# A change to a kernel

A Trainium2 kernel in raw Bass. Each change is traced through the code before it is run; then its result is given, and at the end why.

## The inputs

From the reference program:

~~~python
kernel_name = 'mk_seq_preln_d4_jaxref_r8_8fc7a2'
~~~

The reference program's inputs, by name, type and shape:

~~~text
L0_attn_x: float32 [4, 512, 128]
L0_attn_g1: float32 [128]
L0_attn_b1: float32 [128]
L0_attn_Wqkv_a: float32 [128, 384]
L0_attn_bqkv_a: float32 [384]
L0_attn_Wp_a: float32 [128, 128]
L0_attn_bp_a: float32 [128]
L0_attn_Wqkv_s: float32 [128, 384]
L0_attn_bqkv_s: float32 [384]
L0_attn_Wo_s: float32 [128, 128]
L0_attn_bo_s: float32 [128]
L0_attn_Wo: float32 [128, 128]
L0_attn_bo: float32 [128]
L0_attn_gm: float32 [128]
L0_attn_bm: float32 [128]
L0_attn_W1: float32 [128, 512]
L0_attn_b1m: float32 [512]
L0_attn_W2: float32 [512, 128]
L0_attn_b2m: float32 [128]
L0_ffn_gate_w: float32 [8, 128]
L0_ffn_experts_gate_up: float32 [8, 352, 128]
L0_ffn_experts_down: float32 [8, 128, 176]
L0_ffn_shared_gate_w: float32 [352, 128]
L0_ffn_shared_up_w: float32 [352, 128]
L0_ffn_shared_down_w: float32 [128, 352]
L0_ffn_shared_expert_gate_w: float32 [1, 128]
L1_attn_ln_g: float32 [128]
L1_attn_ln_b: float32 [128]
L1_attn_qkv_w: float32 [384, 128]
L1_attn_qkv_b: float32 [384]
L1_attn_gate_w: float32 [128, 128]
L1_attn_gate_b: float32 [128]
L1_attn_proj_w: float32 [128, 128]
L1_attn_proj_b: float32 [128]
L1_ffn_gate_w: float32 [16, 128]
L1_ffn_gate_bias: float32 [16]
L1_ffn_Wg: float32 [16, 64, 128]
L1_ffn_Wu: float32 [16, 64, 128]
L1_ffn_Wd: float32 [16, 128, 64]
L1_ffn_Ws_g: float32 [128, 128]
L1_ffn_Ws_u: float32 [128, 128]
L1_ffn_Ws_d: float32 [128, 128]
L2_attn_ln_w: float32 [128]
L2_attn_ln_b: float32 [128]
L2_attn_Wi: float32 [64, 128]
L2_attn_bi: float32 [64]
L2_attn_Wf: float32 [64, 128]
L2_attn_bf: float32 [64]
L2_attn_Wz: float32 [64, 128]
L2_attn_bz: float32 [64]
L2_attn_Wo: float32 [64, 128]
L2_attn_bo: float32 [64]
L2_attn_Wp: float32 [128, 64]
L2_attn_bp: float32 [128]
L2_ffn_W_fc: float32 [512, 128]
L2_ffn_W_proj: float32 [128, 512]
L3_attn_wq: float32 [128, 128]
L3_attn_bq: float32 [128]
L3_attn_wk: float32 [128, 128]
L3_attn_bk: float32 [128]
L3_attn_wv: float32 [128, 128]
L3_attn_bv: float32 [128]
L3_attn_wo: float32 [128, 128]
L3_attn_bo: float32 [128]
L3_ffn_router_w: float32 [128, 8]
L3_ffn_router_b: float32 [8]
L3_ffn_w1: float32 [8, 128, 512]
L3_ffn_b1: float32 [8, 512]
L3_ffn_gate: float32 [8, 512]
L3_ffn_w2: float32 [8, 512, 128]
L3_ffn_b2: float32 [8, 128]
L3_ffn_sw1: float32 [128, 256]
L3_ffn_sb1: float32 [256]
L3_ffn_sgate: float32 [256]
L3_ffn_sw2: float32 [256, 128]
L3_ffn_sb2: float32 [128]
L3_ffn_shared_weight: float32 []
L3_ffn_ln_g: float32 [128]
L3_ffn_ln_b: float32 [128]
~~~

## The kernel

This version passes the check below. Parts that the changes do not touch are left out, as marked.

~~~python
from contextlib import ExitStack
import numpy as np
import concourse.bass as bass
from concourse import mybir
F32 = mybir.dt.float32
BF16 = mybir.dt.bfloat16
ALU = mybir.AluOpType
ACT = mybir.ActivationFunctionType
AX = mybir.AxisListType
P = 128
B, L, D, H = 2, 512, 128, 16
E = D // H
NT = B * L // P
TPB = L // P
TOK = B * L
PASSES = 2
HALF = 512
VW = 32
PICK = 4 * E + 4
GROUPS = H // 4
SCALE = float(E) ** -0.5
NEG = -1e30
EPS = 1e-5
SPIKE_STEPS = 5
Q_PARTS = (0, 0, 1, 1, 0, 2)
K_PARTS = (0, 1, 0, 1, 2, 0)
STACK = 96
M_ROW = 96
MOE = {"L0": dict(blocks=14, experts=8, table=9, topk=2, glu=True),
# ... lines 30 to 168 left out
    n0 = MOE["L0"]["blocks"] * P
    gu = g["L0_ffn_experts_gate_up"]
    gate = padded(np.concatenate([gu[:, :176].reshape(-1, D), g["L0_ffn_shared_gate_w"]], 0).T, n0)
# ... lines 172 to 175 left out
    gate = np.concatenate([g["L1_ffn_Wg"].reshape(-1, D), g["L1_ffn_Ws_g"]], 0).T
# ... lines 177 to 199 left out
    last = (n - 1) // 4
# ... lines 201 to 205 left out
def program(nc, T, at, shapes, stop=99):
    with ExitStack() as ctx, ExitStack() as ctx_loop:
        def sb(name, shape, dt=F32):
            return ctx.enter_context(nc.sbuf_tensor(name, shape, dt))
        sems = {}
        def S(name):
            if name not in sems:
                sems[name] = phase["sems"].enter_context(nc.semaphore(name.replace(".", "_")))
            return sems[name]
        ONCE = {n: ctx.enter_context(nc.semaphore(n)) for n in
                ("rows_in", "cf_in", "cb_in", "ones_in", "wall_L0", "wall_L1", "wall_L2", "wall_L3",
                 "zero_in", "v_ready", "half_ready", "stack_zero", "q_zero")}
        PS = ctx.enter_context(nc.psum_tensor("PS", [P, 8, 512], F32))
        X = sb("X", [P, NT, D])
        A = sb("A", [P, NT, D])
        A2 = sb("A2", [P, NT, D])
        AT = sb("AT", [P, TOK])
        NTT = sb("NTT", [P, TOK])
        T0 = sb("T0", [P, TOK])
        T1 = sb("T1", [P, TOK])
        T2 = sb("T2", [P, TOK])
        T3 = sb("T3", [P, TOK])
        OT = sb("OT", [P, TOK])
        QS = sb("QS", [P, H, TOK], BF16)
        KS = sb("KS", [P, H, TOK], BF16)
        V = sb("V", [P, NT, H, VW])
        BIG = sb("BIG", [P, GROUPS, TOK])
        PR = sb("PR", [P, 8, 512])
# ... lines 234 to 243 left out
        GM = sb("GM", [P, NT])
# ... lines 245 to 247 left out
        small = sb("small", [P, 8, NT])
        MX = sb("MX", [P, 2, 16])
        MXR = sb("MXR", [P, 2, 16])
        MP = sb("MP", [P, 2, 4, 3, 4], BF16)
        MR = sb("MR", [48, 512], BF16)
        CW = sb("CW", [P, NT, 17])
        CWR = sb("CWR", [P, NT, 17])
        CP = sb("CP", [P, NT, 3, 17], BF16)
        b1g = sb("b1g", [P, 34, 2])
        GB = sb("GB", [P, PER_EXPERT, 2])
        CE = sb("CE", [P, NT])
        zero = sb("zero", [1, 512], BF16)
        vec = sb("vec", [P, 4])
        def parts_of(which, i):
            n = 3 * which + i
            return BIG[:, n // 2, :].bitcast(BF16)[:, (n % 2) * TOK:(n % 2 + 1) * TOK]
        def w(layer, name, a=0, b=None):
            o, n, r = at[layer][name]
            return WALL[layer][0:r, o + a:o + (n if b is None else b)]
        def cf(name, a=0, b=None):
            o, n, r = at["cf"][name]
            return CF[:, o + a:o + (n if b is None else b)]
        def cb(name):
            o, n, r = at["cb"][name]
            return CB[:, o:o + n]
# ... lines 273 to 277 left out
        def half(h):
            return slice(HALF * h, HALF * (h + 1))
        def tile(t):
            return slice(P * t, P * (t + 1))
        def bank(i, n=1):
            return PS[:, i, :] if n == 1 else PS[:, i:i + n, :].rearrange("p a b -> p (a b)")
        def tok(buf):
            return buf[:, :].rearrange("p (t d) -> p t d", t=NT)
        def flat(buf):
            return buf[:, :, :].rearrange("p t d -> p (t d)")
        with nc.Block() as once:
            @once.sync
            def _(sp):
# ... lines 291 to 300 left out
            def _(v):
                v.memset(QS[:, :, :].rearrange("p h t -> p (h t)").bitcast(F32), 0.0).then_inc(ONCE["q_zero"], 1)
            @once.gpsimd
            def _(g):
# ... lines 305 to 307 left out
                g.memset(V[:, :, :, :], 0.0).then_inc(ONCE["v_ready"], 1)
                g.wait_ge(ONCE["v_ready"], 1)
                g.memset(V[:, :, :, E], 1.0).then_inc(ONCE["v_ready"], 1)
        NORMS = {
# ... lines 312 to 315 left out
            "n1f": (X, False, [(A, AT, None)]),
            "n2": (X, True, [(A2, NTT, (w("L2", "ln_w"), w("L2", "ln_b")))]),
            "n2f": (X, False, [(A, AT, None)]),
# ... lines 319 to 325 stand in the diff
                if before:
                    before(hf)
                for t in range(TPB * hf, TPB * (hf + 1)):
                    v.bn_stats(stats[:, t, :], src[:, t, :]).then_inc(S("norm_stats"), 1)
                v.wait_ge(S("norm_stats"), NT * NORM_AT[k] + TPB * (hf + 1))
                for t in range(TPB * hf, TPB * (hf + 1)):
                    v.bn_aggr(moments[:, t, :], stats[:, t, :]).then_inc(S("norm_moments"), 1)
            def normed(dst, rstd, signal):
                for t in range(NT):
                    if t % TPB == 0:
                        v.wait_ge(S("norm_rstd"), 2 * NORM_AT[k] + t // TPB + 1)
                    v.tensor_scalar(dst[:, t, :], src[:, t, :], moments[:, t, 0:1], small[:, rstd, t:t + 1],
                                    ALU.subtract, ALU.mult).then_inc(S(k + signal), 1)
            if k == "n0":
                normed(A2, 5, "_second")
                normed(A, 1, "_first")
            else:
                if not second or len(turns) == 2:
# ... lines 344 to 355 stand in the diff
                    chain(g.tensor_scalar(small[:, 0, ts], var, EPS, None, ALU.add))
                if NORMS[k][1]:
                    chain(g.tensor_scalar(small[:, 4, ts], var, 1.0 + EPS, EPS * EPS, ALU.mult, ALU.add))
                if first:
                    last = g.tensor_tensor(small[:, 1, ts], small[:, 0, ts], small[:, 7, ts], ALU.pow)
                if NORMS[k][1]:
                    last = g.tensor_tensor(small[:, 5, ts], small[:, 4, ts], small[:, 7, ts], ALU.pow)
                last.then_inc(S("norm_rstd"), 1)
        def tensor_norm(pe, k):
            for s, (src, _, affine) in enumerate(NORMS[k][2]):
                for hf in range(2):
# ... lines 367 to 492 stand in the diff
        def score_1(pe, a, n):
            pl = plan(a)
            G, u = divmod(n, pl["units"])
# ... lines 496 to 498 left out
            if a == "a":
                first = G % TPB == 0
                pe.matmul(bank(b), cb("ident"), cb("mask_q0" if first else "mask_q"), start=True, stop=True, skip_group_check=True)
                for j in range(2):
                    h = 2 * u + j
                    lo = 1 if first else 0
                    last = pe.matmul(PS[:, b, 256 * j + 128 * lo:256 * (j + 1)], QS[0:STACK, h, tile(G)],
                                     KS[0:STACK, h, P * (G - 1 + lo):P * (G + 1)], start=False, stop=True,
                                     skip_group_check=True)
# ... lines 508 to 513 left out
        def max_1(v, a, n):
            pl = plan(a)
# ... lines 516 to 523 left out
        def max_parts(v, a, G, link):
            pl = plan(a)
# ... lines 526 to 528 left out
            m, left = MX[:, G % 2, :], MXR[:, G % 2, :]
# ... lines 530 to 532 left out
            else:
                m, left = (y.rearrange("p (t h) -> p t h", t=4) for y in (m, left))
# ... lines 535 to 549 left out
                    last = pe.transpose(out[0:12, tile(t)], mp[:, 12 * t:12 * (t + 1)], cb("ident"))
# ... lines 551 to 567 left out
        def score_2(pe, a, n):
            pl = plan(a)
# ... lines 570 to 590 left out
        def exp_2(act, a, n):
            pl = plan(a)
# ... lines 593 to 596 left out
        def values(pe, a, i):
            pl = plan(a)
# ... lines 599 to 614 left out
            else:
                bt, g = divmod(G, GROUPS)
                for j in range(4):
                    last = pe.matmul(PS[32 * j:32 * j + 32, 6, :], V[:, TPB * bt + k, 4 * g + j, :],
                                     PR[:, (i * per + j) % 8, :], start=(k == 0), stop=(k == 3),
                                     tile_position=(0, 32 * j))
            last.then_inc(S(a + ".pv"), 1)
# ... lines 622 to 627 stand in the diff
                bt, g = divmod(G, GROUPS)
                i = act.activation(BIG[:, g, half(bt)], bank(6), ACT.Copy)
            i.then_inc(S(a + ".out"), 1)
        def steps(a):
            pl = plan(a)
            n, u = 8 * pl["units"], pl["units"]
            for s in range(-pl["lead"], n):
                one = s + pl["lead"]
                turn = one // u - 1 if one % u == 2 and one >= u and one // u <= 8 else None
# ... lines 637 to 646 stand in the diff
                    turn_max(pe, a, turn)
                if s >= 0:
# ... lines 649 to 652 left out
        def scalar_softmax(act, a):
            pl = plan(a)
# ... lines 655 to 662 left out
        def vector_softmax(v, a, link):
            pl = plan(a)
            for n in range(8 * pl["units"]):
                max_1(v, a, n)
# ... lines 667 to 682 stand in the diff
                    h = 4 * g + j
                    last = pe.matmul(PS[:, i % 2, tile(j)], KS[0:STACK, h, tile(n)], QS[0:STACK, h, tile(n)],
# ... lines 685 to 710 left out
            for n in range(NT):
                if n % TPB < TPB - 1:
                    state(n)
                for g in range(GROUPS):
                    i = GROUPS * n + g + 1
                    if i < GROUPS * NT:
                        products(*divmod(i, GROUPS))
                    through(n, g)
        def vector_linear(v, a):
# ... lines 720 to 726 stand in the diff
                if n % TPB < TPB - 1:
                    v.wait_ge(S(a + ".state"), n - n // TPB + 1)
                    if n >= 1:
                        v.wait_ge(S(a + ".pv"), GROUPS * n)
                    v.tensor_tensor(SM[:, (n + 1) % 2, :], bank(4), cf("block"), ALU.mult
                                    ).then_inc(S(a + ".state_in"), 1)
                for g in range(GROUPS):
# ... lines 734 to 737 left out
                    v.tensor_tensor(PR[:, i % 4, :].rearrange("p (j q) -> p j q", j=4),
# ... lines 739 to 745 stand in the diff
                               ACT.Copy).then_inc(S(a + ".out"), 1)
        def tensor_gather(pe, a):
            pe.wait_ge(S(a + ".out"), 8)
            for hf in range(2):
                for t in range(TPB):
                    for g in range(GROUPS):
                        last = pe.matmul(PS[:, 2 * hf + t // 2, (t % 2) * 4 * PICK + g * PICK:
                                            (t % 2) * 4 * PICK + (g + 1) * PICK],
                                         BIG[:, g, tile(TPB * hf + t)], cf("pick"), start=True, stop=True,
                                         skip_group_check=True)
# ... lines 756 to 759 left out
                    last = pe.transpose(PS[:, 4 + hf, tile(t)], T3[:, tile(TPB * hf + t)], cf("ident"))
# ... lines 761 to 778 left out
        def scalar_gather(act, a):
            for hf in range(2):
                act.wait_ge(S(a + ".ot_turned"), hf + 1)
                act.activation(OT[:, half(hf)], bank(4 + hf), ACT.Copy).then_inc(S(a + ".ot"), 1)
        def tensor_back(pe, name, bias, lhs, rhs, depth=1, ready=None):
            for hf in range(2):
# ... lines 785 to 788 left out
                for t in range(TPB):
                    for k in range(depth):
                        last = pe.matmul(PS[:, 4 + hf, tile(t)], lhs(k, TPB * hf + t), rhs(k, TPB * hf + t),
# ... lines 792 to 803 stand in the diff
            gu, dn, t3 = T["in" + m], T["down" + m], 3 * c["table"]
# ... lines 805 to 827 left out
        def tensor_router(pe, m):
# ... lines 829 to 835 stand in the diff
        def tensor_experts(pe, m):
            c = MOE[m]
            units, t3, E1 = 2 * c["blocks"], 3 * c["table"], c["table"]
            tensor_router(pe, m)
            for hf in range(2):
                pe.matmul(bank(6 if hf == 0 else 5), zero[:, 0:P], zero[:, :], start=True, stop=True,
                          skip_group_check=True)
# ... lines 843 to 851 left out
            def front(n, q):
                s = (q // 2) % 2
                hf = q % 2
                if q % 2 == 0:
                    if isinstance(n, int):
                        pe.wait_ge(S(f"{m}.gu{s}"), 32 * (n // 4 + 1))
                    else:
                        i4, _ = n_parts[0]
# ... lines 860 to 911 left out
        def vector_experts(v, m, link):
            c = MOE[m]
            def unit(n, q):
# ... lines 915 to 918 left out
                src = PR[:, 2 + s, :]
# ... lines 920 to 959 left out
                    last = pe.transpose(PS[0:E1, 2 + hf, tile(t)], CW[:, TPB * hf + t, 0:E1], cf("ident"))
# ... lines 961 to 1016 left out
        def rank_of(v, link, s, n, k, before, out, scratch, scratch2):
            G = s.shape[1]
# ... lines 1019 to 1049 left out
        def vector_route(v, m, link):
# ... lines 1051 to 1070 left out
                link(v.tensor_tensor(sfc, sc, w("L1", "router1_b").unsqueeze(1).to_broadcast([P, NT, 16]), ALU.add))
# ... lines 1072 to 1121 left out
            n3 = 3 * E1
            cp = CPV(m).rearrange("p t (a e) -> p t a e", a=3)
            cw, left = CW[:, :, 0:E1], CWR[:, :, 0:E1]
# ... lines 1125 to 1139 left out
        def vector_add_experts(v, m, link, hf):
            v.wait_ge(S(m + ".down"), 2 * MOE[m]["blocks"] - 1 + hf)
            ts = slice(TPB * hf, TPB * (hf + 1))
# ... lines 1143 to 1153 left out
        def end_phase():
            phase["block"].close()
            numbers = sorted(x.num for x in sems.values())
            assert numbers == list(range(numbers[0], numbers[0] + len(numbers)))
# ... lines 1158 to 1163 stand in the diff
            sp.dma_start(flat(X), T["x"][bass.ds(pass_ * P, P), :]).then_inc(S("x_in"), 16)
            sync_stacks(sp, "a")
# ... lines 1166 to 1174 left out
        def _(g):
            chain = Link(g, S("gpsimd_chain"))
# ... lines 1177 to 1181 left out
        def _(act):
# ... lines 1183 to 1192 left out
            for m in range(4):
                for hf in range(2):
                    act.wait_ge(S("mlp.up"), 2 * m + hf + 1)
                    act.activation(BIG[:, m, half(hf)], bank((2 * m + hf) % 4), ACT.Gelu,
                                   bias=w("L0", "b1m", m, m + 1)).then_inc(S("mlp.gelu"), 1)
# ... lines 1198 to 1212 left out
        def _(v):
# ... lines 1214 to 1216 left out
            v.wait_ge(ONCE["cf_in"], 16)
# ... lines 1218 to 1222 left out
            link(v.tensor_scalar(flat(A2), bank(6, 2), w("L0", "bp_a"), None, ALU.add))
            vector_qk(v, "s", link)
            vector_linear(v, "s")
            vector_gather(v, "s", link)
# ... lines 1227 to 1236 stand in the diff
                v.wait_ge(ONCE["wall_L1"], 16)
                vector_norm(v, "n1", lambda hf: vector_add_experts(v, "L0", link, hf))
                vector_qk(v, "l", link)
# ... lines 1240 to 1246 stand in the diff
                    vector_add_experts(v, "L1", link, hf)
        @block.tensor
        def _(pe):
            pe.wait_ge(ONCE["cf_in"], 16)
            pe.wait_ge(ONCE["zero_in"], 1)
            tensor_norm(pe, "n0")
# ... lines 1253 to 1262 left out
            for hf in range(2):
                pe.wait_ge(S("s.ot"), hf + 1)
                pe.matmul(bank(6 + hf), w("L0", "Wo_s"), OT[:, half(hf)], start=True, stop=True
                          ).then_inc(S("s.proj"), 1)
# ... lines 1267 to 1273 stand in the diff
                    if n >= 4:
                        pe.wait_ge(S("mlp.gelu"), n - 3)
                    pe.matmul(bank(n % 4), w("L0", "W1", P * m, P * (m + 1)), T2[:, half(hf)],
                              start=True, stop=True).then_inc(S("mlp.up"), 1)
            pe.wait_ge(S("mlp.gelu"), 8)
# ... lines 1279 to 1281 left out
                tensor_norm(pe, "n0f")
                tensor_experts(pe, "L0")
            if stop > 2:
                tensor_norm(pe, "n1")
# ... lines 1286 to 1291 left out
                tensor_norm(pe, "n1f")
                tensor_experts(pe, "L1")
# ... lines 1294 to 1296 left out
        def _(sp):
# ... lines 1298 to 1302 left out
            for hf in range(2):
                sp.wait_ge(S("x_final"), hf + 1)
                sp.dma_start(T["out"][bass.ds(pass_ * P, P), half(hf)], flat(X)[:, half(hf)]
                             ).then_inc(S("out_done"), 16)
            sp.wait_ge(S("out_done"), 32)
# ... lines 1308 to 1331 stand in the diff
                    g.wait_ge(S("y_moments"), TPB * (hf + 1))
                    chain(g.tensor_scalar(small[:, 0, ts], moments[:, ts, 1], EPS, None, ALU.add))
# ... lines 1334 to 1336 left out
        def _(act):
            link = Link(act, S("scalar_chain"))
            if stop > 4:
                act.wait_ge(ONCE["wall_L2"], 16)
# ... lines 1341 to 1345 left out
                act.activation(T2[:, :], T2[:, :], ACT.Exp).then_inc(S("g.exp"), 1)
                act.wait_ge(S("g.c"), 1)
                act.activation(T3[:, half(1)], T3[:, half(0)], ACT.Tanh).then_inc(S("g.tanh"), 1)
            if stop > 5:
                scalar_norm(act, "n2f")
                for m in range(4):
                    for hf in range(2):
                        n = 2 * m + hf
                        act.wait_ge(S("spk.up"), n + 1)
# ... lines 1355 to 1360 stand in the diff
                scalar_qk(act, "f")
                scalar_softmax(act, "f")
# ... lines 1363 to 1368 left out
        def _(v):
# ... lines 1370 to 1373 left out
            if stop > 4:
# ... lines 1375 to 1386 left out
                v.tensor_tensor(T2[:, half(1)], lf, ms[:, 1:513], ALU.subtract).then_inc(S("g.arg"), 1)
# ... lines 1388 to 1390 left out
                v.tensor_tensor_scan(T3[:, half(0)], T2[:, half(1)], T2[:, half(0)], 0.0, ALU.mult, ALU.add
                                     ).then_inc(S("g.c"), 1)
# ... lines 1393 to 1399 stand in the diff
                                           in1=PR[:, n % 4, :], op0=ALU.max, op1=ALU.mult
                                           ).then_inc(S("spk.h"), 1)
                def spikes(hf):
                    v.wait_ge(S("spk.back"), hf + 1)
                    y, u = bank(4 + hf), T3[:, half(hf)]
                    m = [T0[:, half(hf)], T1[:, half(hf)]]
                    v.tensor_scalar(m[0], y, -1.0, None, ALU.mult).then_inc(S("spk.step"), 1)
                    v.wait_ge(S("spk.step"), SPIKE_STEPS * hf + 1)
                    for step in range(1, SPIKE_STEPS):
                        old, new = m[(step - 1) % 2], m[step % 2]
# ... lines 1410 to 1423 stand in the diff
            if stop > 6:
                v.wait_ge(ONCE["wall_L3"], 16)
                vector_norm(v, "n3", spikes)
                vector_qk(v, "f", link)
# ... lines 1428 to 1434 stand in the diff
                vector_experts_3(v, link)
                y = tok(T0)
                for hf in range(2):
                    v.wait_ge(S("L3.mixed"), 2 * L3_EXPERTS + hf + 1)
# ... lines 1439 to 1443 left out
                for hf in range(2):
                    v.wait_ge(S("y_rstd"), hf + 1)
                    for t in range(TPB * hf, TPB * (hf + 1)):
                        v.tensor_scalar(y[:, t, :], y[:, t, :], moments[:, t, 0:1], small[:, 1, t:t + 1],
                                        ALU.subtract, ALU.mult).then_inc(S("y_normed"), 1)
                    v.wait_ge(S("y_normed"), TPB * (hf + 1))
                    ts = slice(TPB * hf, TPB * (hf + 1))
                    scale = w("L3", "ln_g3").unsqueeze(1).to_broadcast([P, TPB, D])
                    link(v.tensor_tensor(y[:, ts, :], y[:, ts, :], scale, ALU.mult))
                    v.tensor_tensor(X[:, ts, :], X[:, ts, :], y[:, ts, :], ALU.add).then_inc(S("x_final"), 1)
            else:
                v.memset(vec[:, 3:4], 0.0).then_inc(S("x_final"), 2)
        @block.tensor
# ... lines 1457 to 1463 stand in the diff
                                         start=True, stop=True, tile_position=(0, 64 * b))
                    last.then_inc(S("g.proj"), 1)
                pe.wait_ge(S("g.h"), 1)
                tensor_back(pe, "g.back", "bp", lambda k, t: OT[64 * (t // TPB):64 * (t // TPB) + 64, tile(t % TPB)],
# ... lines 1468 to 1474 stand in the diff
                        pe.wait_ge(S("spk.h"), n - 3)
                    pe.matmul(bank(n % 4), w("L2", "W_fc", P * m, P * (m + 1)), AT[:, half(hf)],
                              start=True, stop=True).then_inc(S("spk.up"), 1)
# ... lines 1478 to 1483 stand in the diff
                tensor_softmax(pe, "f")
                tensor_gather(pe, "f")
# ... lines 1486 to 1488 left out
                tensor_norm(pe, "n3f")
                tensor_experts_3(pe)
        end_phase()
class Link:
    def __init__(self, eng, sem):
        self.eng, self.sem, self.n = eng, sem, 0
# ... lines 1495 to 1499 left out
def kernel(**inputs):
# ... lines 1501 to 1504 left out
    T = {n: nc.dram_tensor("in_" + n, a.shape, mybir.dt.from_np(a.dtype), kind="ExternalInput").ap()
         for n, a in arrays.items()}
    T = {n: ap.bitcast(BF16) if arrays[n].dtype == np.uint16 else ap for n, ap in T.items()}
    T["out"] = nc.dram_tensor("out", (PASSES * P, NT * D), F32, kind="ExternalOutput").ap()
# ... lines 1509 to 1512 left out
~~~

## The check

Each version is built for the chip and then run in the instruction-level simulator with its race detector on. The run must end, and the outputs must be finite and agree with the reference within bounds. A version can fail by a data race, a semaphore race, a deadlock, NaN or inf, wrong values, a read of memory that it has not written, or a refusal by the build. The simulator fills memory that was never written with NaN and refuses most reads of bytes that still belong to an earlier tile. The race detector takes semaphore waits and drains, with what follows from them, as order. Queue order serves between TensorE's matmuls and transposes, except in the row-tile case below; on another engine it does not order a compute instruction's write after an earlier compute instruction's read, whatever the distance. It also counts as data races, when nothing orders them, two engines on one PSUM bank and 32-partition quadrant, reads included; two matmuls from different row tiles of one tiling mode into one bank and quadrant; and two Pool instructions in which different Q7 cores both read or both write the same 16 partitions, the cores being counted from each operand's start partition. A wait on an engine's compute instruction covers its earlier compute instructions. Most reads of SBUF or PSUM bytes last written under another tensor's name are refused, padding included.

## Change 1, to the kernel above

~~~diff
--- before.py
+++ after.py
@@ -319,7 +319,12 @@
             "n3": (X, False, [(A, NTT, None)]),
             "n3f": (X, False, [(A, AT, None)]),
         }
-        NORM_AT = {k: i if i < 5 else i - 5 for i, k in enumerate(NORMS)}
+        PHASE_1 = ("n0", "n0m", "n0f", "n1", "n1f")
+        NORM_AT = {k: i if i < len(PHASE_1) else i - len(PHASE_1) for i, k in enumerate(NORMS)}
+        TURNED_AT = {k: 2 * sum(len(NORMS[j][2]) for j in NORMS if NORM_AT[j] < NORM_AT[k] and
+                                (j in PHASE_1) == (k in PHASE_1)) for k in NORMS}
+        def wait_norm(eng, k, n):
+            eng.wait_ge(S("norm_in"), TURNED_AT[k] + n)
         def vector_norm(v, k, before=None):
             src, second, turns = NORMS[k]
             for hf in range(2):
@@ -344,12 +349,10 @@
                     normed(tok(T1) if k == "n0m" else A, 1, "_first")
                 if second:
                     normed(A2, 5, "_second")
-        def gpsimd_norm(g, k, chain, before=None):
+        def gpsimd_norm(g, k, chain):
             first = not NORMS[k][1] or k != "n2"
             for hf in range(2):
                 ts = slice(TPB * hf, TPB * (hf + 1))
-                if before:
-                    before(hf)
                 g.wait_ge(S("norm_moments"), NT * NORM_AT[k] + TPB * (hf + 1))
                 var = moments[:, ts, 1]
                 if first:
@@ -367,126 +370,161 @@
                     pe.wait_ge(S(k + ("_second" if src is A2 else "_first")), TPB * (hf + 1))
                     for t in range(TPB):
                         last = pe.transpose(PS[:, 2 * s + hf, tile(t)], src[:, TPB * hf + t, :], cf("ident"))
-                    last.then_inc(S(k + "_turned"), 1)
+                    last.then_inc(S("norm_turned"), 1)
         def scalar_norm(act, k):
             for s, (_, dst, affine) in enumerate(NORMS[k][2]):
                 for hf in range(2):
-                    act.wait_ge(S(k + "_turned"), 2 * s + hf + 1)
+                    act.wait_ge(S("norm_turned"), TURNED_AT[k] + 2 * s + hf + 1)
                     if affine is None:
                         i = act.activation(dst[:, half(hf)], bank(2 * s + hf), ACT.Copy)
                     else:
                         i = act.activation(dst[:, half(hf)], bank(2 * s + hf), ACT.Identity,
                                            bias=affine[1], scale=affine[0])
-                    i.then_inc(S(k + "_in"), 1)
+                    i.then_inc(S("norm_in"), 1)
         LAYER = {"a": "L0", "s": "L0", "l": "L1", "f": "L3"}
         FROM = {"a": "n0", "s": "n0", "l": "n1", "f": "n3"}
         LINEAR = {"s": (SCALE, 1.0, 1e-4, 1e-6), "l": (None, None, 0.0, 1e-5)}
         def tensor_qkv(pe, a):
             lay = LAYER[a]
-            pe.wait_ge(S(FROM[a] + "_in"), 4 if a == "l" else 2)
             pe.wait_ge(ONCE["wall_" + lay], 16)
             if a == "a":
                 pe.wait_ge(ONCE["rows_in"], 16)
             if a == "s":
                 pe.wait_ge(S("a.ot"), 2)
-            for i, m in enumerate(("_wq", "_wk")):
+            if a == "l":
                 for hf in range(2):
+                    wait_norm(pe, "n1", hf + 1)
+                    pe.matmul(bank(4 + hf), w(lay, "gate_w"), AT[:, half(hf)], start=True, stop=True
+                              ).then_inc(S("l.gate"), 1)
+            def heads(hf):
+                wait_norm(pe, FROM[a], hf + (3 if a == "l" else 1))
+                for i, m in enumerate(("_wq", "_wk")):
                     pe.matmul(bank(2 * i + hf), w(lay, a + m), NTT[:, half(hf)], start=True, stop=True
                               ).then_inc(S(a + ".qk"), 1)
-            if a == "l":
-                for hf in range(2):
-                    pe.matmul(bank(4 + hf), w(lay, "gate_w"), AT[:, half(hf)], start=True, stop=True
-                              ).then_inc(S("l.gate"), 1)
-                pe.wait_ge(S("l.gate_sig"), 1)
-                for t in range(NT):
-                    last = pe.matmul(PS[:, 6, t:t + 1], T2[:, tile(t)], cf("ones"), start=(t == 0), stop=True,
-                                     skip_group_check=True)
+            def gate_mean(hf):
+                pe.wait_ge(S("l.gate_sig"), hf + 1)
+                for t in range(TPB):
+                    last = pe.matmul(PS[:, 6 + hf, t:t + 1], T2[:, tile(TPB * hf + t)], cf("ones"),
+                                     start=(t == 0), stop=True, skip_group_check=True)
                 last.then_inc(S("l.gate_mean"), 1)
-                pe.wait_ge(S("l.gate_inverse"), 1)
-                for hf in range(2):
-                    for t in range(TPB):
-                        last = pe.transpose(PS[:, 6 + hf, tile(t)], GM[:, TPB * hf + t:TPB * hf + t + 1]
-                                            .to_broadcast([P, P]), cf("ident"))
-                    last.then_inc(S("l.gate_row"), 1)
-            for hf in range(2):
+            def gate_row(hf):
+                pe.wait_ge(S("l.gate_inverse"), hf + 1)
+                for t in range(TPB):
+                    last = pe.transpose(PS[:, 6 + hf, tile(t)], GM[:, TPB * hf + t:TPB * hf + t + 1]
+                                        .to_broadcast([P, P]), cf("ident"))
+                last.then_inc(S("l.gate_row"), 1)
+            def values_of(hf):
                 pe.matmul(bank(4 + hf), row("ones"), row4(a + "_bv"), start=True, stop=True, skip_group_check=True)
                 for t in range(TPB):
                     last = pe.matmul(PS[:, 4 + hf, tile(t)], NTT[:, tile(TPB * hf + t)], w(lay, a + "_wv"),
                                      start=False, stop=True, skip_group_check=True)
                 last.then_inc(S(a + ".v"), 1)
-        def vector_v(v, a):
-            for hf in range(2):
-                v.wait_ge(S(a + ".v"), hf + 1)
-                if a == "a":
-                    v.wait_ge(ONCE["v_ready"], 2)
-                v.tensor_copy(V[:, TPB * hf:TPB * (hf + 1), :, 0:E],
-                              bank(4 + hf).rearrange("p (t h e) -> p t h e", t=TPB, h=H)
-                              ).then_inc(S(a + ".v_in"), 1)
+            if a == "l":
+                heads(0)
+                gate_mean(0)
+                heads(1)
+                gate_mean(1)
+                gate_row(0)
+                values_of(0)
+                gate_row(1)
+                values_of(1)
+            else:
+                for hf in range(2):
+                    heads(hf)
+                    values_of(hf)
+        def vector_v(v, a, hf):
+            v.wait_ge(S(a + ".v"), hf + 1)
+            if a == "a":
+                v.wait_ge(ONCE["v_ready"], 2)
+            v.tensor_copy(V[:, TPB * hf:TPB * (hf + 1), :, 0:E],
+                          bank(4 + hf).rearrange("p (t h e) -> p t h e", t=TPB, h=H)
+                          ).then_inc(S(a + ".v_in"), 1)
         def scalar_qk(act, a):
             lay = LAYER[a]
-            if a in "af":
-                for i, (dst, bias) in enumerate(((T0, "_bq"), (T1, "_bk"))):
-                    act.wait_ge(S(a + ".qk"), 2 * i + 2)
-                    act.activation(dst[:, :], bank(2 * i, 2), ACT.Identity, bias=w(lay, a + bias)
-                                   ).then_inc(S(a + ".f"), 1)
-            else:
-                if a == "l":
-                    act.wait_ge(S("l.gate"), 2)
-                    act.activation(T2[:, :], bank(4, 2), ACT.Sigmoid, bias=w("L1", "gate_b")
+            if a == "l":
+                for hf in range(2):
+                    act.wait_ge(S("l.gate"), hf + 1)
+                    act.activation(T2[:, half(hf)], bank(4 + hf), ACT.Sigmoid, bias=w("L1", "gate_b")
                                    ).then_inc(S("l.gate_sig"), 1)
+            for hf in range(2):
                 for i, dst in enumerate((T0, T1)):
-                    act.wait_ge(S(a + ".z"), i + 1)
-                    act.activation((T2 if i == 0 else T3)[:, :], dst[:, :], ACT.Exp).then_inc(S(a + ".e"), 1)
-            for i, dst in enumerate((T0, T1)):
-                act.wait_ge(S(a + ".f"), i + 1)
-                act.activation(parts_of(i, 0), dst[:, :], ACT.Copy).then_inc(S(a + ".p0"), 1)
-            for i in range(2):
-                act.wait_ge(S(a + ".r"), i + 1)
-                act.activation(parts_of(i, 1), (T2, T3)[i][:, :], ACT.Copy).then_inc(S(a + ".p1"), 1)
+                    n, dst, e, src = 2 * hf + i, dst[:, half(hf)], (T2, T3)[i][:, half(hf)], bank(2 * i + hf)
+                    bias = w(lay, a + ("_bq", "_bk")[i])
+                    if a == "l":
+                        act.wait_ge(S("l.z"), n + 1)
+                        act.activation(e, dst, ACT.Exp).then_inc(S("l.e"), 1)
+                        act.wait_ge(S("l.e"), n + 1)
+                        act.activation(dst, dst, ACT.Relu).then_inc(S("l.relu"), 1)
+                    elif a == "s":
+                        act.wait_ge(S("s.qk"), n + 1)
+                        if i == 0:
+                            act.wait_ge(S("s.bias"), 1)
+                            bias = vec[:, 2:3]
+                        act.activation(e, src, ACT.Exp, bias=bias, scale=SCALE if i == 0 else 1.0
+                                       ).then_inc(S("s.e"), 1)
+                        act.activation(dst, src, ACT.Relu, bias=bias, scale=SCALE if i == 0 else 1.0
+                                       ).then_inc(S("s.relu"), 1)
+                    else:
+                        act.wait_ge(S(a + ".qk"), n + 1)
+                        act.activation(dst, src, ACT.Identity, bias=bias).then_inc(S(a + ".f"), 1)
+                        act.activation(parts_of(i, 0)[:, half(hf)], src, ACT.Identity, bias=bias
+                                       ).then_inc(S(a + ".p0"), 1)
+                if a in LINEAR:
+                    for i, dst in enumerate((T0, T1)):
+                        act.wait_ge(S(a + ".f"), 2 * hf + i + 1)
+                        act.activation(parts_of(i, 0)[:, half(hf)], dst[:, half(hf)], ACT.Copy
+                                       ).then_inc(S(a + ".p0"), 1)
+                for i in range(2):
+                    act.wait_ge(S(a + ".r"), 2 * hf + i + 1)
+                    act.activation(parts_of(i, 1)[:, half(hf)], (T2, T3)[i][:, half(hf)], ACT.Copy
+                                   ).then_inc(S(a + ".p1"), 1)
         def vector_qk(v, a, link):
             lay = LAYER[a]
-            if a in LINEAR:
-                sq, sk, plus, _ = LINEAR[a]
+            if a == "s":
+                v.tensor_scalar(vec[:, 2:3], w("L0", "s_bq"), SCALE, None, ALU.mult).then_inc(S("s.bias"), 1)
+            for hf in range(2):
+                hs, ts = half(hf), slice(TPB * hf, TPB * (hf + 1))
                 if a == "l":
-                    v.wait_ge(S("l.gate_mean"), 1)
-                    link(v.tensor_scalar(GM[:, :], PS[:, 6, 0:NT], EPS, None, ALU.add))
-                    v.reciprocal(GM[:, :], GM[:, :]).then_inc(S("l.gate_inverse"), 1)
-                    v.wait_ge(S("l.gate_row"), 2)
-                    link(v.tensor_tensor(T3[:, :], bank(6, 2), T2[:, :], ALU.mult))
-                for i, (dst, bias, s) in enumerate(((T0, "_bq", sq), (T1, "_bk", sk))):
-                    v.wait_ge(S(a + ".qk"), 2 * i + 2)
-                    if a == "l":
-                        z = v.scalar_tensor_tensor(out=dst[:, :], in0=bank(2 * i, 2), scalar=w(lay, a + bias),
-                                                   in1=T3[:, :], op0=ALU.add, op1=ALU.mult)
-                    else:
-                        z = v.tensor_scalar(dst[:, :], bank(2 * i, 2), w(lay, a + bias), s, ALU.add, ALU.mult)
-                    z.then_inc(S(a + ".z"), 1)
-                for i, dst in enumerate((T0, T1)):
-                    e = (T2, T3)[i]
-                    v.wait_ge(S(a + ".e"), i + 1)
-                    link(v.tensor_scalar(e[:, :], e[:, :], 1.0, plus, ALU.min, ALU.add))
-                    v.scalar_tensor_tensor(out=dst[:, :], in0=dst[:, :], scalar=0.0, in1=e[:, :],
-                                           op0=ALU.max, op1=ALU.add).then_inc(S(a + ".f"), 1)
-                v.wait_ge(S(a + ".f"), 2)
-            for i, (src, left) in enumerate(((T0, T2), (T1, T3))):
-                v.wait_ge(S(a + ".p0"), i + 1)
-                v.tensor_tensor(left[:, :], src[:, :], parts_of(i, 0), ALU.subtract).then_inc(S(a + ".r"), 1)
-            vector_v(v, a)
-            for i, left in enumerate((T2, T3)):
-                v.wait_ge(S(a + ".p1"), i + 1)
-                v.tensor_tensor(parts_of(i, 2), left[:, :], parts_of(i, 1), ALU.subtract
-                                ).then_inc(S(a + ".p2"), 1)
+                    v.wait_ge(S("l.gate_mean"), hf + 1)
+                    link(v.tensor_scalar(GM[:, ts], PS[:, 6 + hf, 0:TPB], EPS, None, ALU.add))
+                    v.reciprocal(GM[:, ts], GM[:, ts]).then_inc(S("l.gate_inverse"), 1)
+                    v.wait_ge(S("l.gate_row"), hf + 1)
+                    link(v.tensor_tensor(T3[:, hs], bank(6 + hf), T2[:, hs], ALU.mult))
+                    for i, (dst, bias) in enumerate(((T0, "_bq"), (T1, "_bk"))):
+                        v.wait_ge(S("l.qk"), 2 * hf + i + 1)
+                        v.scalar_tensor_tensor(out=dst[:, hs], in0=bank(2 * i + hf), scalar=w(lay, a + bias),
+                                               in1=T3[:, hs], op0=ALU.add, op1=ALU.mult).then_inc(S("l.z"), 1)
+                if a in LINEAR:
+                    for i, dst in enumerate((T0, T1)):
+                        e = (T2, T3)[i][:, hs]
+                        if a == "s":
+                            v.wait_ge(S("s.e"), 2 * hf + i + 1)
+                            link(v.tensor_scalar(e, e, 1.0, LINEAR[a][2], ALU.min, ALU.add))
+                        v.wait_ge(S(a + ".relu"), 2 * hf + i + 1)
+                        v.scalar_tensor_tensor(out=dst[:, hs], in0=e, scalar=1.0 + LINEAR[a][2], in1=dst[:, hs],
+                                               op0=ALU.min, op1=ALU.add).then_inc(S(a + ".f"), 1)
+                    v.wait_ge(S(a + ".f"), 2 * hf + 2)
+                for i, (src, left) in enumerate(((T0, T2), (T1, T3))):
+                    v.wait_ge(S(a + ".p0"), 2 * hf + i + 1)
+                    v.tensor_tensor(left[:, hs], src[:, hs], parts_of(i, 0)[:, hs], ALU.subtract
+                                    ).then_inc(S(a + ".r"), 1)
+                vector_v(v, a, hf)
+                for i, left in enumerate((T2, T3)):
+                    v.wait_ge(S(a + ".p1"), 2 * hf + i + 1)
+                    v.tensor_tensor(parts_of(i, 2)[:, hs], left[:, hs], parts_of(i, 1)[:, hs], ALU.subtract
+                                    ).then_inc(S(a + ".p2"), 1)
+        STACK_DMAS = 16 * (len(Q_PARTS) + len(K_PARTS))
         def sync_stacks(sp, a):
             sp.wait_ge(ONCE["stack_zero"], 1)
             sp.wait_ge(ONCE["q_zero"], 1)
-            for part in range(3):
-                for i, (dst, groups) in enumerate(((QS, Q_PARTS), (KS, K_PARTS))):
-                    sp.wait_ge(S(a + f".p{part}"), i + 1)
-                    for g, p in enumerate(groups):
-                        if p == part:
-                            sp.dma_start(dst[E * g:E * (g + 1), :, :], parts_of(i, part)
-                                         ).then_inc(S(a + ".stacked"), 16)
-        STACK_DMAS = 16 * (len(Q_PARTS) + len(K_PARTS))
+            for hf in range(2):
+                for part in range(3):
+                    for i, (dst, groups) in enumerate(((QS, Q_PARTS), (KS, K_PARTS))):
+                        sp.wait_ge(S(a + f".p{part}"), 2 * hf + i + 1)
+                        for g, p in enumerate(groups):
+                            if p == part:
+                                sp.dma_start(dst[E * g:E * (g + 1), :, half(hf)], parts_of(i, part)[:, half(hf)]
+                                             ).then_inc(S(a + f".stacked{hf}"), 16)
         def plan(a):
             u = 8 if a == "a" else 16
             return dict(units=u, per=2 if a == "a" else 4, lead=u + u // 2)
@@ -622,6 +660,9 @@
         def copy_out(act, a, G):
             pl = plan(a)
             act.wait_ge(S(a + ".pv"), (G + 1) * (pl["units"] // pl["per"]))
+            if G == 0:
+                act.wait_ge(S(a + ".stacked0"), STACK_DMAS)
+                act.wait_ge(S(a + ".stacked1"), STACK_DMAS)
             if a == "a":
                 i = act.activation(BIG[:, :, tile(G)], bank(6).rearrange("p (g q) -> p g q", g=GROUPS), ACT.Copy)
             else:
@@ -637,10 +678,13 @@
                 yield s, (one if one < n else None), turn
         def tensor_softmax(pe, a):
             pl = plan(a)
-            pe.wait_ge(S(a + ".stacked"), STACK_DMAS)
+            pe.wait_ge(S(a + ".p0"), 4)
+            pe.wait_ge(S(a + ".stacked0"), STACK_DMAS)
             pe.wait_ge(ONCE["ones_in"], 16)
             pe.wait_ge(ONCE["cb_in"], 16)
             for s, one, turn in steps(a):
+                if one == 4 * pl["units"]:
+                    pe.wait_ge(S(a + ".stacked1"), STACK_DMAS)
                 if one is not None:
                     score_1(pe, a, one)
                 if turn is not None:
@@ -667,16 +711,18 @@
                 if n % pl["units"] == pl["units"] - 1:
                     max_parts(v, a, n // pl["units"], link)
         def tensor_linear(pe, a):
-            pe.wait_ge(S(a + ".f"), 2)
             pe.wait_ge(S(a + ".v_in"), 2)
             for hf in range(2):
+                pe.wait_ge(S(a + ".f"), 2 * hf + 2)
                 for t in range(TPB):
                     last = pe.transpose(PS[:, 4 + hf, tile(t)], T1[:, tile(TPB * hf + t)], cf("ident"))
                 last.then_inc(S(a + ".k_turned"), 1)
             pe.wait_ge(S(a + ".k_in"), 2)
-            pe.wait_ge(S(a + ".stacked"), STACK_DMAS)
+            pe.wait_ge(S(a + ".stacked0"), STACK_DMAS)
             def products(n, g):
                 i = GROUPS * n + g
+                if i == GROUPS * TPB:
+                    pe.wait_ge(S(a + ".stacked1"), STACK_DMAS)
                 if i >= 2:
                     pe.wait_ge(S(a + ".masked"), i - 1)
                 for j in range(4):
@@ -720,7 +766,7 @@
             for hf in range(2):
                 v.wait_ge(S(a + ".k_turned"), hf + 1)
                 if hf == 0:
-                    v.wait_ge(S(a + ".p2"), 2)
+                    v.wait_ge(S(a + ".p2"), 4)
                 v.tensor_copy(T2[:, half(hf)], bank(4 + hf)).then_inc(S(a + ".k_in"), 1)
             mask = cf("causal").unsqueeze(1).to_broadcast([P, 4, P])
             for n in range(NT):
@@ -739,7 +785,8 @@
                                     bank(i % 2).rearrange("p (j q) -> p j q", j=4), mask, ALU.mult
                                     ).then_inc(S(a + ".masked"), 1)
         def scalar_linear(act, a):
-            act.wait_ge(S(a + ".stacked"), STACK_DMAS)
+            act.wait_ge(S(a + ".stacked0"), STACK_DMAS)
+            act.wait_ge(S(a + ".stacked1"), STACK_DMAS)
             for n in range(NT):
                 act.wait_ge(S(a + ".pv"), GROUPS * (n + 1))
                 act.activation(BIG[:, :, tile(n)], bank(2 + n % 2).rearrange("p (g q) -> p g q", g=GROUPS),
@@ -792,12 +839,11 @@
                                          start=(not bias and t == 0 and k == 0), stop=True,
                                          skip_group_check=True)
                 last.then_inc(S(name), 1)
-        def vector_back(v, name, dst, other, done, hf):
+        def vector_back(v, name, dst, other, link, hf):
             v.wait_ge(S(name), hf + 1)
             ts = slice(TPB * hf, TPB * (hf + 1))
-            v.tensor_tensor(dst[:, ts, :], bank(4 + hf).rearrange("p (t d) -> p t d", t=TPB),
-                            other[:, ts, :], ALU.add).then_inc(S(done), 1)
-            v.wait_ge(S(done), hf + 1)
+            link(v.tensor_tensor(dst[:, ts, :], bank(4 + hf).rearrange("p (t d) -> p t d", t=TPB),
+                                 other[:, ts, :], ALU.add))
         FFN = {"L0": "n0f", "L1": "n1f", "L3": "n3f"}
         def sync_experts(sp, m):
             c = MOE[m]
@@ -829,7 +875,7 @@
             NR = {"L0": 9, "L1": 16, "L3": 8}[m]
             for t in range(NT):
                 if t % TPB == 0:
-                    pe.wait_ge(S(FFN[m] + "_in"), t // TPB + 1)
+                    wait_norm(pe, FFN[m], t // TPB + 1)
                 last = pe.matmul(PS[:, 7, 32 * t:32 * t + NR], AT[:, tile(t)], w(m, "router" + m[1]),
                                  start=(t == 0), stop=True, skip_group_check=True)
             last.then_inc(S(m + ".logits"), 1)
@@ -1158,6 +1204,8 @@
             nc.all_engine_barrier(sems_to_clear=range(numbers[0], numbers[-1] + 1))
             phase["sems"].close()
             sems.clear()
+        def SPIKES(n):
+            return PR[:, 6 + n % 2, :].bitcast(BF16)[:, HALF * (n // 2 % 2):HALF * (n // 2 % 2 + 1)]
         block = begin_phase()
         @block.sync
         def _(sp):
@@ -1227,10 +1275,10 @@
             v.wait_ge(S("s.proj"), 2)
             v.scalar_tensor_tensor(out=flat(A2), in0=bank(6, 2), scalar=w("L0", "bo_s"), in1=flat(A2),
                                    op0=ALU.add, op1=ALU.add).then_inc(S("s.sum"), 1)
-            vector_norm(v, "n0m", lambda hf: vector_back(v, "mixed", tok(T0), A, "x1", hf))
+            vector_norm(v, "n0m", lambda hf: vector_back(v, "mixed", tok(T0), A, link, hf))
             link(v.tensor_tensor(flat(X), flat(X), T0[:, :], ALU.add))
             if stop > 1:
-                vector_norm(v, "n0f", lambda hf: vector_back(v, "mlp.back", X, X, "mlp.done", hf))
+                vector_norm(v, "n0f", lambda hf: vector_back(v, "mlp.back", X, X, link, hf))
                 vector_route(v, "L0", link)
                 vector_experts(v, "L0", link)
             if stop > 2:
@@ -1240,7 +1288,7 @@
                 vector_linear(v, "l")
                 vector_gather(v, "l", link)
             if stop > 3:
-                vector_norm(v, "n1f", lambda hf: vector_back(v, "l.back", X, X, "l.done", hf))
+                vector_norm(v, "n1f", lambda hf: vector_back(v, "l.back", X, X, link, hf))
                 vector_route(v, "L1", link)
                 vector_experts(v, "L1", link)
                 for hf in range(2):
@@ -1267,7 +1315,7 @@
             pe.wait_ge(S("s.sum"), 1)
             tensor_back(pe, "mixed", "bo", lambda k, t: flat(A2)[:, tile(t)], lambda k, t: w("L0", "Wo"))
             tensor_norm(pe, "n0m")
-            pe.wait_ge(S("n0m_in"), 2)
+            wait_norm(pe, "n0m", 2)
             for m in range(4):
                 for hf in range(2):
                     n = 2 * m + hf
@@ -1308,24 +1356,9 @@
         @block.gpsimd
         def _(g):
             chain = Link(g, S("gpsimd_chain"))
-            def count(hf):
-                spiked = OT[:, half(hf)]
-                for step in range(SPIKE_STEPS):
-                    m, n = (T0, T1)[step % 2][:, half(hf)], T2[:, half(hf)]
-                    g.wait_ge(S("spk.step"), SPIKE_STEPS * hf + step + 1)
-                    if step == 0:
-                        i = g.tensor_scalar(n, m, -1.0, None, ALU.is_lt)
-                    else:
-                        g.wait_ge(S("spk.counted"), SPIKE_STEPS * hf + step)
-                        chain(g.tensor_scalar(spiked, m, -1.0, None, ALU.is_lt))
-                        i = g.tensor_tensor(n, n, spiked, ALU.add)
-                    i.then_inc(S("spk.counted"), 1)
             for i, k in enumerate(("n2", "n2f", "n3", "n3f")):
                 if stop > i + 4:
-                    gpsimd_norm(g, k, chain, count if k == "n3" else None)
-            if stop == 6:
-                count(0)
-                count(1)
+                    gpsimd_norm(g, k, chain)
             if stop > 7:
                 for hf in range(2):
                     ts = slice(TPB * hf, TPB * (hf + 1))
@@ -1355,6 +1388,21 @@
                         if n >= 4:
                             act.wait_ge(S("spk.h"), n - 3)
                         act.activation(PR[:, n % 4, :], bank(n % 4), ACT.Relu).then_inc(S("spk.relu"), 1)
+            def spiked(hf):
+                for step in range(SPIKE_STEPS):
+                    n = SPIKE_STEPS * hf + step
+                    sign = PR[:, 4 + n % 2, :]
+                    act.wait_ge(S("spk.step"), n + 1)
+                    if n >= 2:
+                        act.wait_ge(S("spk.spiked"), n - 1)
+                    act.activation(sign, (T0, T1)[step % 2][:, half(hf)], ACT.Sign, scale=-0.5,
+                                   bias=small[:, 7, 0:1]).then_inc(S("spk.sign"), 1)
+                    act.wait_ge(S("spk.sign"), n + 1)
+                    if n >= 4:
+                        act.wait_ge(S("spk.counted"), n - 3)
+                    act.activation(SPIKES(n), sign, ACT.Relu).then_inc(S("spk.spiked"), 1)
+                spiked(0)
+                spiked(1)
             if stop > 6:
                 act.wait_ge(ONCE["wall_L3"], 16)
                 scalar_norm(act, "n3")
@@ -1393,7 +1441,7 @@
                 v.wait_ge(S("g.tanh"), 1)
                 v.tensor_tensor(OT[:, half(0)], T1[:, half(1)], T3[:, half(1)], ALU.mult).then_inc(S("g.h"), 1)
             if stop > 5:
-                vector_norm(v, "n2f", lambda hf: vector_back(v, "g.back", X, X, "g.done", hf))
+                vector_norm(v, "n2f", lambda hf: vector_back(v, "g.back", X, X, link, hf))
                 for n in range(8):
                     v.wait_ge(S("spk.relu"), n + 1)
                     v.scalar_tensor_tensor(out=BIG[:, n // 2, half(n % 2)], in0=bank(n % 4), scalar=0.0,
@@ -1410,14 +1458,15 @@
                         link(v.scalar_tensor_tensor(out=u, in0=old, scalar=0.9, in1=y,
                                                     op0=ALU.mult, op1=ALU.subtract))
                         if step >= 2:
-                            v.wait_ge(S("spk.counted"), SPIKE_STEPS * hf + step - 1)
+                            v.wait_ge(S("spk.sign"), SPIKE_STEPS * hf + step - 1)
                         v.scalar_tensor_tensor(out=new, in0=old, scalar=-1.0, in1=u,
                                                op0=ALU.is_lt, op1=ALU.add).then_inc(S("spk.step"), 1)
                         v.wait_ge(S("spk.step"), SPIKE_STEPS * hf + step + 1)
                     v.wait_ge(S("spk.counted"), SPIKE_STEPS * (hf + 1))
                     ts = slice(TPB * hf, TPB * (hf + 1))
-                    link(v.scalar_tensor_tensor(out=X[:, ts, :], in0=tok(T2)[:, ts, :], scalar=1.0 / SPIKE_STEPS,
-                                                in1=X[:, ts, :], op0=ALU.mult, op1=ALU.add))
+                    link(v.scalar_tensor_tensor(out=X[:, ts, :], in0=bank(6 + hf).rearrange("p (t d) -> p t d", t=TPB),
+                                                scalar=1.0 / SPIKE_STEPS, in1=X[:, ts, :],
+                                                op0=ALU.mult, op1=ALU.add))
                 if stop == 6:
                     spikes(0)
                     spikes(1)
@@ -1428,7 +1477,7 @@
                 vector_softmax(v, "f", link)
                 vector_gather(v, "f", link)
             if stop > 7:
-                vector_norm(v, "n3f", lambda hf: vector_back(v, "f.back", X, X, "f.done", hf))
+                vector_norm(v, "n3f", lambda hf: vector_back(v, "f.back", X, X, link, hf))
                 vector_route(v, "L3", link)
                 shift = w("L3", "ln_b3").unsqueeze(1).to_broadcast([P, NT, D])
                 link(v.tensor_tensor(X[:, :, :], X[:, :, :], shift, ALU.add))
@@ -1457,7 +1506,7 @@
         def _(pe):
             if stop > 4:
                 tensor_norm(pe, "n2")
-                pe.wait_ge(S("n2_in"), 2)
+                wait_norm(pe, "n2", 2)
                 for i, m in enumerate(("Wi", "Wf", "Wz", "Wo")):
                     for b in range(B):
                         last = pe.matmul(PS[64 * b:64 * b + 64, i, :], w("L2", m), NTT[:, half(b)],
@@ -1468,7 +1517,7 @@
                             lambda k, t: w("L2", "Wp")[64 * (t // TPB):64 * (t // TPB) + 64, :])
             if stop > 5:
                 tensor_norm(pe, "n2f")
-                pe.wait_ge(S("n2f_in"), 2)
+                wait_norm(pe, "n2f", 2)
                 for n in range(8):
                     m, hf = divmod(n, 2)
                     if n >= 4:
@@ -1478,6 +1527,14 @@
                 pe.wait_ge(S("spk.h"), 8)
                 tensor_back(pe, "spk.back", None, lambda k, t: BIG[:, k, tile(t)],
                             lambda k, t: w("L2", "W_proj", P * k, P * (k + 1)), depth=4)
+                def counted(hf):
+                    for step in range(SPIKE_STEPS):
+                        n = SPIKE_STEPS * hf + step
+                        pe.wait_ge(S("spk.spiked"), n + 1)
+                        pe.matmul(bank(6 + hf), cb("ident"), SPIKES(n), start=(step == 0), stop=True,
+                                  skip_group_check=True).then_inc(S("spk.counted"), 1)
+                counted(0)
+                counted(1)
             if stop > 6:
                 tensor_norm(pe, "n3")
                 tensor_qkv(pe, "f")
~~~

### Trace

1. The hunks in order.
 - Norm table: `NORM_AT` rewritten with `PHASE_1`; new `TURNED_AT`, `wait_norm`; per-norm semaphores become `norm_turned` and `norm_in`.
 - `gpsimd_norm`: loses `before`.
 - `tensor_qkv`, `vector_v`, `scalar_qk`, `vector_qk`: everything split per half; banks 0-7, T0-T3, GM, `vec[:, 2:3]`, `parts_of` in BIG.
 - `sync_stacks`: DMAs per half, `.stacked0` and `.stacked1`.
 - `copy_out`, `tensor_softmax`, `tensor_linear`, `vector_linear`, `scalar_linear`: waits on the split semaphores.
 - `vector_back`: the result goes through `link`.
 - `tensor_router` and others: `wait_norm`.
 - `SPIKES(n)`: bf16 slots in PR rows 6 and 7.
 - Second phase: the GPSIMD `count` is removed; ScalarE gains `spiked`, TensorE gains `counted`, VectorE's `spikes` waits on `spk.sign` and reads `bank(6 + hf)`.

2. `TURNED_AT` by hand. In the second phase n2, n2f, n3 and n3f have one turn each, so the bases are 0, 2, 4, 6. `scalar_norm` waits for base + 2s + hf + 1, and `tensor_norm` increments `norm_turned` once per half. For n3, half 0: 5 of a running count. One engine increments and queue order keeps the norms in sequence. In the first phase the n1 entry is hidden, but `heads` uses `hf + 3` for "l", matching two turns with AT first, as `wait_norm(pe, "n1", hf + 1)` reads AT. The formula counts turns from the same table that the loops walk, so the totals agree.

3. Gate path of "l". `bank(4 + hf)` is written by the gate matmul and read by Sigmoid. Does `values_of(0)` overwrite bank 4 while ScalarE reads it? `gate_mean(0)` has waited `l.gate_sig` 1, and `values_of(1)` follows the wait for 2. Bank 6 carries column sums, then the transposes: `gate_row(0)` waits `l.gate_inverse` 1, incremented by the reciprocal that runs after the linked read of `PS[:, 6, 0:TPB]`. Bank 7 is handled by count 2. The order in `vector_qk` needs gate_mean 1, gate_inverse 1, gate_row 1, l.z, and so on; TensorE issues `gate_mean(1)` before `gate_row(0)`, which needs only ScalarE's sigmoid of half 1, and ScalarE issues both sigmoids first. No cycle there.

4. The qk counts. `heads(hf)` increments `.qk` for q then k, so n + 1 = 2hf + i + 1 is the right value. For "s", ScalarE writes e then relu; VectorE waits for `s.e` and later `s.relu` 2hf + i + 1. The `link` on `e` orders the in-place min before the second instruction. The formula min(e, 1 + plus) + relu: for "s", after min(e,1) + plus the second min with 1 + plus is idle; for "l" plus is 0.0, so min(e, 1) + relu. Both match the earlier elu + 1 form. `s.bias` is written by VectorE before ScalarE uses `vec[:, 2:3]`, under a wait.

5. Stacks. Per half there are 6 + 6 DMAs at 16 each, so `STACK_DMAS` = 192 per semaphore, which is the value waited for. `score_1` for one = 4·units starts token tile 4, the first of half 1, and `tensor_softmax` waits `.stacked1` there. For "a", tile G reads `KS` from `P * (G - 1 + lo)`, where G = 4 has lo = 1, so no later tile is read early. In `products`, i = GROUPS·TPB = 16 is tile 4. `parts_of` lies in BIG, and `copy_out` waits for both semaphores before it writes BIG.

6. `vector_back`: the removed `done` waits are replaced by `link`, the same helper that serialises other VectorE instructions in this kernel. Closed for the printed callers.

7. The spike exchange, TensorE side. Under `if stop > 5:`, at 16 columns, stands `def counted(hf):` and, at the same 16 columns, `counted(0)` and `counted(1)`. So they are real calls. The first issues `pe.wait_ge(S("spk.spiked"), n + 1)` with n = 0, that is a wait for 1. The matmul into `bank(6)` then increments `spk.counted`.

8. The spike exchange, ScalarE side. Who increments `spk.spiked`? The only printed line is `act.activation(SPIKES(n), sign, ACT.Relu).then_inc(S("spk.spiked"), 1)` inside `spiked`. Its `def spiked(hf):` stands at 12 columns, the column of `if stop > 6:`, which ends the `if stop > 5:` body. The function's body is at 16 columns, its `for step` too. The lines `spiked(0)` and `spiked(1)` are also at 16 columns, the body's own level, after the loop. They belong to the function. Is there any call from outside it? The next printed statements are `if stop > 6:`, `act.wait_ge(ONCE["wall_L3"], 16)`, `scalar_norm(act, "n3")`, then `scalar_qk` and `scalar_softmax`. The lines left out there are untouched by the change and the name is new, so they do not call it. The definition is made and never run; the recursion inside it never starts either.

9. Following the values. With no Sign or Relu issued, `spk.sign` and `spk.spiked` stay 0. VectorE: `spikes(0)` issues step 0 (`spk.step` 1), step 1 (2), then at step 2 `v.wait_ge(S("spk.sign"), SPIKE_STEPS * hf + step - 1)` asks for 1. It stays there. TensorE stays at `spk.spiked` >= 1 in `counted(0)`, so `spk.counted` stays 0 and `tensor_norm(pe, "n3")` is never reached. ScalarE passes on to `scalar_norm(act, "n3")` and waits `norm_turned` 5, which TensorE would have to raise. GPSIMD waits in `gpsimd_norm` for n3 on `norm_moments`, which `vector_norm` would raise only after `spikes`. Every engine concerned is blocked.

10. Could another increment release them? The removed `count` on GPSIMD raised `spk.counted`, never `spk.sign` or `spk.spiked`, and it is gone with both its call sites. The Trainium skill's hang page names an unsatisfiable semaphore wait as a usual cause of a kernel-level hang; this is one.

11. Other spike operands, briefly. `bank(6 + hf)` accumulates bf16 matmuls with `start` on step 0 only, one group per bank, and `SPIKES` slots repeat every 4, behind the `spk.counted` wait. These would be sound if the instructions were issued.

12. Weighing. The first-phase rearrangement closes at the places traced. The unissued `spiked` is certain on every schedule once the second phase reaches the spike loop, and it leaves TensorE and VectorE waiting on counts nobody raises. The forecast is a hang.

Verdict before the run: it deadlocks (chance of passing: 3 in 100).

### Result

The version deadlocked.

~~~text
DeadlockException: Deadlock detected!
simulate(): machine quiescent with 66 timeline(s) still parked — deadlock:
  core 0 I-4353: parked on SemWait { wait: SyncWait { sync_type: semaphore, id: 247, ant_name: Some("f_p0"), wait_mode: sem_ge_imm, wait_value: Some(1), wait_reg: None }, receive_overhead_ns: 0 }
  core 0 I-4477: parked on SemWait { wait: SyncWait { sync_type: semaphore, id: 239, ant_name: Some("norm_moments"), wait_mode: sem_ge_imm, wait_value: Some(20), wait_reg: None }, receive_overhead_ns: 35 }
  core 0 I-4540: parked on SemWait { wait: SyncWait { sync_type: semaphore, id: 234, ant_name: Some("norm_turned"), wait_mode: sem_ge_imm, wait_value: Some(5), wait_reg: None }, receive_overhead_ns: 8 }
[cut]
~~~

## Trying a fix

Steps 8 and 9 found this fault: `norm_turned` 5 is ScalarE's wait for n3, `norm_moments` 20 is GPSIMD's and `f_p0` 1 the stack queue's. The cut list hides the rest. The repair must call `spiked` from outside its body, under the guard its partners have.

~~~diff
--- before.py
+++ after.py
@@ -1402,4 +1402,5 @@
                         act.wait_ge(S("spk.counted"), n - 3)
                     act.activation(SPIKES(n), sign, ACT.Relu).then_inc(S("spk.spiked"), 1)
+            if stop > 5:
                 spiked(0)
                 spiked(1)
~~~

ScalarE now issues ten Sign and Relu pairs before n3, so `spk.sign` and `spk.spiked` rise and `counted` can give VectorE its 5 and 10. The slot waits close: `spk.sign` guards T0 and T1, `spk.counted` n - 3 guards the four bf16 slots. New risks are the bias in `small[:, 7, 0:1]`, likely -0.5 but filled on a left-out line, and a race in the f layer that the hang hid. Passing is the likelier outcome. Chance of passing: 87 in 100.

The patched version passed the check.

The pass confirms that the uncalled `spiked` was the whole obstacle to this check; the patched version was not run on a chip. The patch cures the fault: the Sign and Relu pairs are really issued. It adds no wait beyond those already written in `spiked`, which are now issued, and gives up no part of the change, and no other printed place has the same slip. The forecast's -0.5 in `small[:, 7, 0:1]` was a guess at a left-out line, marked as likely.

## Why change 1 failed

A wait is met only by an increment that is issued, and a nested Python function issues nothing until a line outside its body calls it; both follow from the program's own text. Before the change, GPSIMD's `count` was handed to `gpsimd_norm` for n3 and called there per half, or called twice under `if stop == 6:`. The instructions are missing from the program itself, so a chip would hang too (not run).

The trace in hindsight. Steps 7 to 9 decided it and hold: the real calls of `counted`, the uncalled `spiked`, and the waits that this leaves open. Step 9 gave the wait of 5 and named GPSIMD's wait on `norm_moments` without its number.

Step 5 is loose in one place: G as the token tile fits "a" only. For "f", `divmod(G, GROUPS)` makes G = 4 the first head group of batch 1, which is also the first to need half 1, so the wait stands at the right place for both.

Step 6 rests on `Link`, whose lines after `__init__` are left out. The pass of the patched version supports steps 2 to 6 and step 11, in the simulator only; no run tested those hunks alone.

To carry over. When a change puts instructions in a nested function, check by column that a line outside its body calls it or hands it to code that does, and that the increments really issued reach the count of every wait that depends on them.
